# Two gated self-attention layers, the second with max-pooled keys, on images

A Trainium2 kernel in raw Bass, and a series of changes to it. Each change is traced through the code, then its result is given.

For each of 4 images the kernel runs layer 0 over 8 query chunks of 32 key tiles, then layer 1 over 8 query chunks of 8 pooled key tiles. PE computes a score tile, ACT takes its exponential into a four-slot ring, GpSimd splits off the low part, and VectorE adds the tile into acc while PE multiplies it by the values. `make_plan` spreads the other jobs (projections, score maxima, row sums, scaling, pooling, residual adds) over the tile steps, most with a place inside their step and, where one is needed, a PSUM bank such as X0 or X1. Every engine walks the same plan in its own stream. Counting semaphores order them: a `full` and `free` pair for each bank, with `USE` numbering the bank's jobs in plan order, and counters such as `acc_done`, `psums_ready` and `low_sums` for the running sums.

## The inputs

The reference program's inputs, by name, type and shape:

~~~text
x: float32 [4, 256, 64, 64]
L0_conv_Wq: float32 [32, 256]
L0_conv_bq: float32 [32]
L0_conv_Wk: float32 [32, 256]
L0_conv_bk: float32 [32]
L0_conv_Wv: float32 [256, 256]
L0_conv_bv: float32 [256]
L0_conv_gamma: float32 [1]
L1_conv_theta_w: float32 [32, 256]
L1_conv_theta_b: float32 [32]
L1_conv_phi_w: float32 [32, 256]
L1_conv_phi_b: float32 [32]
L1_conv_g_w: float32 [128, 256]
L1_conv_g_b: float32 [128]
L1_conv_out_w: float32 [256, 128]
L1_conv_out_b: float32 [256]
L1_conv_gamma: float32 [1]
~~~

## The kernel

This version passes the check below. Parts that the changes do not touch are left out, as marked.

~~~python
from collections import namedtuple
from contextlib import ExitStack
import concourse.bass as bass
from concourse import mybir
B, C, N = 4, 256, 4096
P = 128
DK = C // 8
DV = C // 2
CT = C // P
R3 = 3 * DK
CH = 512
NCH = N // CH
SUBS = CH // P
IMG_W = 64
PW = IMG_W // 2
KT = (N // P, N // 4 // P)
KC = (N // CH, N // 4 // CH)
VT = (CT, 1)
WCOLS = 2 * P + C + DV
W_KQ, W_V, W_G = (0, P), 2 * P, 2 * P + C
COL_KQ, COL_BV, COL_BG, COL_BO, COL_G0, COL_G1 = (0, 1), 2, 4, 5, 7, 8
NCOLS = 9
PHASE = NCH * KT[0], NCH * KT[1]
IMAGE = sum(PHASE)
TILES = B * IMAGE
RING = 4
SRING = 3
AHEAD, SPLIT_AHEAD, SUM_AHEAD = 3, 2, 2
QSLOTS = 12
ASLOTS, PSLOTS = 4, 2
X0, X1, Y, S0, S1, S2, O0, A = range(8)
Job = namedtuple("Job", "name l b c k")
Entry = namedtuple("Entry", "place job")
def tile_no(l, b, n, t=0):
    return b * IMAGE + l * PHASE[0] + n * KT[l] + t
def tile_at(g):
    b, r = divmod(g, IMAGE)
    l = int(r >= PHASE[0])
    n, t = divmod(r - l * PHASE[0], KT[l])
    return l, b, n, t
def chunk_no(l, b, n):
    return (2 * b + l) * NCH + n
def chunk_before(l, b, n):
    k = chunk_no(l, b, n) - 1
    return (k // NCH % 2, k // (2 * NCH), k % NCH) if k >= 0 else None
def wide(l, b, n):
    return l == 0 and n < NCH - 1
def gated(l, b):
    return l == 1 or b == 0
def begin_step(h, ahead):
    l, b, _, _ = tile_at(h)
    return max(h - ahead, tile_no(l, b, 0) if gated(l, b) else 0)
def begun_at(g, ahead):
    return [h for h in range(g, min(g + ahead + 1, TILES)) if begin_step(h, ahead) == g]
def make_plan():
    before, during, bank = {}, {}, {}
    def on(job, at):
        bank[job] = at
        return job
    def maxima(l, b, n, kc, sub, at):
        return on(Job("ST", l, b, n, kc * SUBS + sub), at)
    def project0(b, c, banks):
        k, v0, v1 = banks
        return (on(Job("K0", 0, b, c, 0), k), Job("K0L", 0, b, c, 0),
                on(Job("V0", 0, b, c, 0), v0), Job("V0L", 0, b, c, 0),
                on(Job("V0", 0, b, c, 1), v1), Job("V0L", 0, b, c, 1))
    def rounding(l, b, c):
        return [Job("X", l, b, c, 0)] + [Job("XL", l, b, c, k) for k in range(CT)]
    def put(g, place, *jobs):
        for job in jobs:
            during.setdefault(g, []).append(Entry(place, job))
    turn = [X1, Y, S0, S1, S2]
    st_turn = [X0, O0, A]
    begin = [*rounding(0, 0, 0), *rounding(0, 0, 1)]
    for c in range(NCH):
        k, kl, v0, vl0, v1, vl1 = project0(0, c, [turn[(3 * c + i) % len(turn)] for i in range(3)])
        st = [maxima(0, 0, 0, c - 1, s, st_turn[(4 * c + s) % 3]) for s in range(SUBS)] if c else []
        begin += st[:2] + [k, v0, kl] + st[2:] + [vl0, v1, vl1]
        if c + 2 < NCH:
            begin += rounding(0, 0, c + 2)
    begin += [maxima(0, 0, 0, NCH - 1, s, (X0, O0, A, X1)[s]) for s in range(SUBS)]
    begin.append(on(Job("M", 0, 0, 0, 0), X0))
    before[0] = begin
    for b in range(B):
        more = b + 1 < B
        for n in range(NCH):
            g = tile_no(0, b, n)
            prev = chunk_before(0, b, n)
            if prev is not None:
                if wide(*prev):
                    for k in range(SUBS):
                        put(g + 1 + k, 1, Job("R", *prev, k))
                    put(g + 1 + SUBS, 1, Job("D2", *prev, 0))
                else:
                    put(g, 1, on(Job("D2", *prev, 0), X1))
                if prev[0] == 0:
                    c, h = prev[2], g + 1 + SUBS
                    put(h + 1, 1, Job("N", *prev, 0))
                    put(h + 3, 1, Job("N", *prev, 1))
                    put(h + 5, 1, Job("X", 1, b, c, 0))
                    put(h + 6, 1, Job("XL", 1, b, c, 0))
                    put(h + 8, 1, Job("XL", 1, b, c, 1))
                    put(h + 10, 1, on(Job("K1", 1, b, c, 0), X1))
                    put(h + 11, 1, Job("K1K", 1, b, c, 0), Job("K1Q", 1, b, c, 0))
                    put(h + 12, 1, Job("K1M", 1, b, c, 0), Job("K1L", 1, b, c, 0))
                    put(h + 13, 3, on(Job("G1", 1, b, c, 0), X1))
                    put(h + 15, 1, on(Job("T1", 1, b, c, 0), X1))
                    put(h + 16, 1, Job("T1L", 1, b, c, 0))
                else:
                    for k in range(CT):
                        put(g + 3 + 2 * k, 1, on(Job("Z", *prev, k), X1))
                        put(g + 3 + 1 + 2 * k, 1, Job("ZA", *prev, k))
            put(g + 22, 1, Job("XB", 0, b, n, 0))
            if n + 1 < NCH:
                steps = sorted([(t, 3 if t else 1, X0) for t in range(26) if t not in (3, 6)]
                               + [(t, 1, X1) for t in (8, 11, 14, 18 if n else 17, 22, 23, 24, 25)], key=lambda e: e[:2])
                for i, (t, place, at) in enumerate(steps):
                    put(g + t, place, maxima(0, b, n + 1, i // SUBS, i % SUBS, at))
                put(g + 27, 1, Job("M", 0, b, n + 1, 0))
            else:
                for i, (t, place, at) in enumerate([(t, 3, X0) for t in range(28)]):
                    put(g + t, place, maxima(1, b, i // SUBS, 0, i % SUBS, at))
                if more:
                    for c in range(2):
                        put(g + 20 + 5 * c, 1, Job("X", 0, b + 1, c, 0))
                        put(g + 21 + 5 * c, 1, Job("XL", 0, b + 1, c, 0))
                        put(g + 23 + 5 * c, 1, Job("XL", 0, b + 1, c, 1))
            if wide(0, b, n):
                put(g + KT[0] - SUM_AHEAD, 3, Job("PL", 0, b, n, 0))
            if wide(0, b, n):
                put(g + KT[0], 1, on(Job("D1", 0, b, n, 0), X1))
            else:
                put(g + KT[0] - 1, 2, on(Job("D1", 0, b, n, 0), X1))
        last, c = (0, b, NCH - 1), NCH - 1
        d2 = on(Job("D2", *last, 0), X0)
        k1, g1 = on(Job("K1", 1, b, c, 0), X0), on(Job("G1", 1, b, c, 0), S0)
        t1 = on(Job("T1", 1, b, c, 0), S0)
        st = [maxima(1, b, 0, 1, s, (X1, Y, S1, S2)[s]) for s in range(SUBS)]
        m0 = on(Job("M", 1, b, 0, 0), X1)
        add = [Job("N", *last, k) for k in range(CT)]
        rnd = rounding(1, b, c)
        k1k, k1q, k1m, k1l = (Job(name, 1, b, c, 0) for name in ("K1K", "K1Q", "K1M", "K1L"))
        t1l = Job("T1L", 1, b, c, 0)
        if more:
            k0, k0l, v00, v00l, v01, v01l = project0(b + 1, 0, (S1, Y, S0))
            k1_, k1_l, v10, v10l, v11, v11l = project0(b + 1, 1, (S2, X1, S1))
            k2, k2l, v20, v20l, v21, v21l = project0(b + 1, 2, (O0, Y, X1))
            before[tile_no(1, b, 0)] = [
                d2, k0, v00, *add, v01, *rnd, k0l, v00l, v01l, k1_, v10, k1_l, v10l, v11, v11l,
                k1, *rounding(0, b + 1, 2), k1k, g1, k1m, t1, *rounding(0, b + 1, 3), *st, k2, v20, m0,
                k1q, k1l, t1l, k2l, v20l]
        else:
            before[tile_no(1, b, 0)] = [d2, *add, *rnd, k1, k1k, g1, k1m, t1, *st, m0, k1q, k1l, t1l]
        for n in range(NCH):
            g = tile_no(1, b, n)
            if n:
                prev = (1, b, n - 1)
                put(g, 1, on(Job("D2", *prev, 0), X0))
                for k in range(CT):
                    put(g + 2 + 2 * k, 3, on(Job("Z", *prev, k), X0))
                    put(g + 2 + 1 + 2 * k, 3, Job("ZA", *prev, k))
                if n + 1 < NCH:
                    put(g, 1, Job("M", 1, b, n + 1, 0))
                if n in (4, 5):
                    for i in range(2):
                        put(g + 5 + i, 1, maxima(1, b, NCH - 1, 0, 2 * (n - 4) + i, X1))
            else:
                for s in range(SUBS):
                    put(g + s, 3, maxima(1, b, 1, 1, s, X0))
                put(g + 5, 1, Job("M", 1, b, 1, 0))
            put(g + KT[1] - 1, 2, on(Job("D1", 1, b, n, 0), X0))
            if n + 2 < NCH:
                for s, (t, place) in enumerate(((4, 3), (5, 3), (6, 3), (7, 3))):
                    put(g + t, place, maxima(1, b, n + 2, 1, s, Y))
            if more:
                if n < NCH - 1:
                    for s, (t, place, at) in enumerate(((2, 3, Y), (3, 3, Y), (5, 3, X0), (6, 3, X0))):
                        put(g + t, place, maxima(0, b + 1, 0, n, s, at))
                if n == NCH - 2:
# ... lines 180 to 183 left out
        if more:
# ... lines 185 to 190 left out
            for c in range(3, NCH):
                k, kl, v0, vl0, v1, vl1 = project0(b + 1, c, (X1, X1, X1))
                put(g + k_at[c], 3, k)
                put(g + k_at[c] + 2, 1, kl)
# ... lines 195 to 202 left out
    tail = (1, B - 1, NCH - 1)
    end = [on(Job("D2", *tail, 0), X0)]
    end += [on(Job("Z", *tail, k), (X0, X1)[k]) for k in range(CT)] + [Job("ZA", *tail, k) for k in range(CT)]
    for entries in during.values():
        entries.sort(key=lambda e: e.place)
    return before, during, end, bank
BEFORE, DURING, END, BANK = make_plan()
def job_order():
    for g in range(TILES):
        for job in BEFORE.get(g, ()):
            yield job
        for entry in DURING.get(g, ()):
            yield entry.job
    for job in END:
        yield job
USE, USES = {}, [0] * 8
ROUND, HIGH = {}, {}
LAST_READ = []
ROW_OF = {}
for _job in job_order():
# ... lines 223 to 225 left out
    if _job.name == "X":
        ROUND[_job] = len(ROUND)
        LAST_READ.append(Job("G1", 1, _job.b, _job.c, 0) if _job.l else Job("V0", 0, _job.b, _job.c, 1))
    if _job.name in ("M", "D2") and _job not in BANK and not (_job.name == "D2" and wide(*_job[1:4])):
        ROW_OF[_job] = sum(j.name == _job.name for j in ROW_OF)
    if _job.name in ("K0", "V0", "K1Q", "K1K", "T1"):
        HIGH[_job] = len(HIGH)
LAST_MAX, LAST_ON_Y, LAST_ON = {}, {}, {}
# ... lines 234 to 238 left out
for _g, _jobs in BEFORE.items():
    for _job in _jobs:
        if _job in BANK and BANK[_job] >= S0:
            LAST_ON[_g, BANK[_job]] = _job
def build(nc, x_d, w_d, wo_d, cols_d, y_d):
    f32, f32r = mybir.dt.float32, mybir.dt.float32r
    ALU, ACT, AX = mybir.AluOpType, mybir.ActivationFunctionType, mybir.AxisListType
# ... lines 246 to 248 left out
    spill_v = nc.dram_tensor("spill", [B, C, N], f32, kind="Internal").ap().rearrange("b (t p) n -> p (b t) n", p=P)
    ctx = ExitStack()
    with ctx:
        def sb(name, shape, dt=f32):
            return ctx.enter_context(nc.sbuf_tensor(name, shape, dt))
        def pb(name):
            return ctx.enter_context(nc.psum_tensor(name, [P, CH], f32))
        def sem(name):
            return ctx.enter_context(nc.semaphore(name))
# ... lines 258 to 310 left out
        def chunk(n):
            return slice(n * CH, (n + 1) * CH)
        def q_slot(l, b, n):
            return chunk_no(l, b, n) % QSLOTS
        def image0(b, n):
            return b * NCH + n
        def a_slot(l, b, n):
            k = chunk_no(l, b, n)
            return k % ASLOTS, k // ASLOTS
        def x_of(b, c):
            p = image0(b, c)
            if p < ASLOTS:
                return xa[p], xa_in[p], 16
            p -= ASLOTS
            return xp[p % PSLOTS], xp_in[p % PSLOTS], 16 * (p // PSLOTS + 1)
        def wait(eng, sem_, value):
            if value > 0:
                eng.wait_ge(sem_, value)
        def wait_full(eng, job):
            eng.wait_ge(full[BANK[job]], USE[job] + 1)
        def wait_free(eng, job):
            eng.wait_ge(free[BANK[job]], USE[job] + 1)
        def wait_scaled(eng, l, b, c):
            wait_free(eng, Job("D1" if wide(l, b, c) else "D2", l, b, c, 0))
        KQ_K, KQ_Q, NM = slice(0, 2 * DK), slice(2 * DK, R3), slice(R3, R3 + 2)
        Q_PAD = slice(2 * DK, P)
# ... lines 337 to 339 left out
        def _(sp):
            def load_p(p):
                b, c = divmod(p, NCH)
                dst, loaded, _ = x_of(b, c)
                sp.dma_start(dst[:, :, :], x_v[:, b * CT:(b + 1) * CT, chunk(c)]).then_inc(loaded, 16)
            def load_a(l, b, n):
                slot, _ = a_slot(l, b, n)
                source = spill_v if l else x_v
                sp.dma_start(xa[slot][:, :, :], source[:, b * CT:(b + 1) * CT, chunk(n)]).then_inc(xa_in[slot], 16)
            def store_a(l, b, n):
                slot, turn = a_slot(l, b, n)
                target = y_v if l else spill_v
                if l:
                    sp.wait_ge(y_ready, CT * image0(b, n) + CT)
                else:
                    sp.wait_ge(x1_ready, CT * image0(b, n) + CT)
                sp.dma_start(target[:, b * CT:(b + 1) * CT, chunk(n)], xa[slot][:, :, :]).then_inc(xa_out[slot], 16)
            def reload(l, b, n):
                nxt = chunk_no(l, b, n) + ASLOTS
                if nxt < B * 2 * NCH:
                    slot, turn = a_slot(l, b, n)
                    sp.wait_ge(xa_out[slot], 16 * (turn + 1))
                    if l == 0:
                        sp.wait_ge(xl_ready, CT * ROUND[Job("X", 1, b, n, 0)] + CT)
                    load_a(nxt // NCH % 2, nxt // (2 * NCH), nxt % NCH)
            def entry(job):
                name, l, b, c, k = job
                row = chunk_no(l, b, c)
                if name in ("N", "ZA") and k == CT - 1:
                    store_a(l, b, c)
                elif name == "XL" and l == 1 and k == CT - 1:
                    reload(0, b, c)
                elif name == "M" and job in ROW_OF:
                    i = ROW_OF[job]
                    sp.wait_ge(nm_turn, i + 1)
                    row = queries[NM, q_slot(l, b, c), :].bitcast(f32).rearrange("h (s i r) -> h s i r", i=SUBS, r=DK)
                    for q in range(SUBS):
                        sp.dma_start(row[:, :, q, :], nm_turned[q * DK:q * DK + 2 * SUBS, :]).then_inc(nm_in, 16)
# ... lines 378 to 380 left out
            with nc.allow_non_contiguous_dma(reason="rows of one value per partition"):
                for g in range(TILES):
# ... lines 383 to 386 left out
                    for e in DURING.get(g, ()):
                        entry(e.job)
                        if e.job.name == "ZA" and e.job.k == CT - 1:
                            late.setdefault(g + 2, []).append(e.job)
                for job in END:
# ... lines 392 to 395 left out
        def _(pool):
# ... lines 397 to 404 left out
            def split_prob(h):
                i = h % RING
                pool.wait_ge(ph_ready, h + 1)
                wait(pool, av_done, h - RING + 1)
                nc.gpsimd.tensor_tensor(out=prob_l[:, i, :], in0=prob[:, i, :], in1=prob_h[:, i, :].bitcast(f32),
                                        op=ALU.subtract).then_inc(pl_ready, 1)
            def entry(job):
                name, l, b, c, k = job
                if name == "XL":
                    r = ROUND[Job("X", l, b, c, 0)]
                    src = xa[a_slot(0, b, c)[0]] if l else x_of(b, c)[0]
                    pool.wait_ge(xh_ready, r + 1)
                    nc.gpsimd.tensor_tensor(out=xl[r % 2][:, k, :], in0=src[:, k, :],
                                            in1=xh[r % 2][:, k, :].bitcast(f32),
                                            op=ALU.subtract).then_inc(xl_ready, 1)
                elif name == "N":
                    slot, _ = a_slot(0, b, c)
                    pool.wait_ge(xb_ready, CT * image0(b, c) + CT)
                    if k == 0:
                        pool.wait_ge(normed, image0(b, c) + 1)
                    else:
                        wait_scaled(pool, 0, b, c)
                    nc.gpsimd.tensor_tensor(out=xa[slot][:, k, :], in0=osb[:, k, :], in1=xa[slot][:, k, :],
                                            op=ALU.add).then_inc(x1_ready, 1)
                elif name == "ZA":
                    slot, turn = a_slot(1, b, c)
                    pool.wait_ge(xa_in[slot], 16 * (turn + 1))
                    wait_free(pool, Job("Z", 1, b, c, k))
                    nc.gpsimd.tensor_tensor(out=xa[slot][:, k, :], in0=zc[:, k, :], in1=xa[slot][:, k, :],
                                            op=ALU.add).then_inc(y_ready, 1)
            for g in range(TILES):
                for job in BEFORE.get(g, ()):
                    entry(job)
                for h in begun_at(g, SPLIT_AHEAD):
                    split_prob(h)
                for e in DURING.get(g, ()):
# ... lines 441 to 444 left out
        def _(act):
            act.dma_start(w_sb, w_v).then_inc(w_in, 16)
            act.dma_start(wo[:, :], wo_d).then_inc(cols_in, 16)
            act.dma_start(cols[:, :], cols_d).then_inc(cols_in, 16)
            act.wait_ge(cols_in, 32)
            for ct in range(CT):
                nc.scalar.activation(gbv[:, ct:ct + 1], cols[:, COL_BV + ct:COL_BV + ct + 1], ACT.Copy,
                                     scale=cols[:, COL_G0:COL_G0 + 1]).then_inc(act_setup, 1)
            def load_p(p):
                b, c = divmod(p, NCH)
                dst, loaded, _ = x_of(b, c)
                act.dma_start(dst[:, :, :], x_v[:, b * CT:(b + 1) * CT, chunk(c)]).then_inc(loaded, 16)
            def exps(h):
                i, s = h % RING, h % SRING
                act.wait_ge(s_full, h + 1)
                wait(act, pl_ready, h - RING + 1)
                wait(act, acc_done, h - RING + 1)
                nc.scalar.activation(prob[:, i, :], s_ps[s][:, :], ACT.Exp).then_inc(p_ready, 1)
                wait(act, av_done, h - RING + 1)
                nc.scalar.activation(prob_h[:, i, :], s_ps[s][:, :], ACT.Exp).then_inc(ph_ready, 1)
            def copy_o(l, b, n):
                act.wait_ge(av_done, tile_no(l, b, n, KT[l] - 1) + 1)
                prev = chunk_before(l, b, n)
                if prev is not None:
                    if prev[0] == 0:
                        act.wait_ge(x1_ready, CT * image0(*prev[1:]) + CT)
                    else:
                        wait_scaled(act, *prev)
                nc.scalar.activation(osb[:, 0, :], o_ps[0][:, :], ACT.Copy).then_inc(o_act, 1)
            def copy_acc(l, b, n):
                prev = chunk_before(l, b, n)
                if prev is not None:
                    wait_full(act, Job("D1", *prev, 0))
                act.wait_ge(acc_done, tile_no(l, b, n, KT[l] - 1) + 1)
                if not wide(l, b, n):
                    wait(act, y_ready, CT * (image0(b, n) - 1) + 1 if l and n else CT * NCH * b)
                nc.scalar.activation(psums[:, :] if wide(l, b, n) else zc[:, 0, :], acc[:, :],
                                     ACT.Copy).then_inc(psums_ready, 1)
            def biased(l, dst, src, rows):
                return nc.scalar.activation(dst, src, ACT.Identity, bias=cols[rows, COL_KQ[l]:COL_KQ[l] + 1])
            def entry(job):
                name, l, b, c, k = job
                bank = aux[BANK[job]] if job in BANK else None
                if name == "X":
                    r = ROUND[job]
                    if l:
                        src = xa[a_slot(0, b, c)[0]]
                        act.wait_ge(x1_ready, CT * image0(b, c) + CT)
                    else:
                        src, loaded, count = x_of(b, c)
                        act.wait_ge(loaded, count)
                    if r >= 2:
                        wait_full(act, LAST_READ[r - 2])
                    nc.scalar.activation(xh[r % 2][:, :, :], src[:, :, :], ACT.Copy).then_inc(xh_ready, 1)
                elif name == "XB":
                    slot, turn = a_slot(0, b, c)
                    act.wait_ge(xa_in[slot], 16 * (turn + 1))
                    if image0(b, c) < ASLOTS:
                        act.wait_ge(xl_ready, CT * ROUND[Job("X", 0, 0, c, 0)] + CT)
                    for ct in range(CT):
                        nc.scalar.activation(xa[slot][:, ct, :], xa[slot][:, ct, :], ACT.Identity,
                                             bias=gbv[:, ct:ct + 1]).then_inc(xb_ready, 1)
                elif name in ("K0", "K1Q"):
                    q = queries[:, q_slot(l, b, c), :]
                    if l:
                        job = Job("K1", 1, b, c, 0)
                        bank = aux[BANK[job]]
                    wait_full(act, job)
                    if l == 0:
                        biased(0, keys[0][KQ_K, chunk(c)], bank[KQ_K, :], KQ_K)
                    biased(l, q[Q_PAD, :], bank[Q_PAD, :], Q_PAD)
                    biased(l, q[0:DK, :], bank[KQ_Q, :], KQ_Q).then_inc(high_ready, 1)
                elif name == "K1K":
                    act.wait_ge(ppool_ready, image0(b, c) + 1)
                    biased(1, keys[1][KQ_K, c * P:(c + 1) * P], ppool[:, :], KQ_K).then_inc(high_ready, 1)
                elif name == "V0":
                    wait_full(act, job)
                    at = c * SUBS + 2 * k
                    nc.scalar.activation(vh[0][:, at:at + 2, :], bank[:, :].rearrange("p (t m) -> p t m", t=2),
                                         ACT.Copy).then_inc(high_ready, 1)
                    p = image0(b, c) + PSLOTS
                    if k == 1 and ASLOTS + PSLOTS <= p < B * NCH:
                        load_p(p)
                elif name == "T1":
                    wait_full(act, job)
                    nc.scalar.activation(vh[1][:, c, :], bank[:, 0:P], ACT.Copy).then_inc(high_ready, 1)
                elif name == "Z":
                    j = image0(b, c)
                    wait(act, y_ready, CT * (j - 1) + k + 1)
                    wait_full(act, Job("D1", 1, b, c, 0))
                    wait_full(act, job)
                    nc.scalar.activation(zc[:, k, :], bank[:, :], ACT.Identity, bias=cb[:, k:k + 1],
                                         scale=cols[:, COL_G1:COL_G1 + 1]).then_inc(free[BANK[job]], 1)
            act.wait_ge(act_setup, 2)
            act.wait_ge(dve_setup, 4)
            for g in range(TILES):
                l, b, n, t = tile_at(g)
                if t == 0 and g:
                    copy_o(*chunk_before(l, b, n))
                for job in BEFORE.get(g, ()):
                    entry(job)
                if t == KT[l] - SUM_AHEAD:
                    copy_acc(l, b, n)
                for h in begun_at(g, AHEAD):
                    exps(h)
                for e in DURING.get(g, ()):
                    entry(e.job)
            copy_o(1, B - 1, NCH - 1)
            for job in END:
                entry(job)
        @block.vector
        def _(dve):
            nc.vector.memset(keys[0][R3:P, :].bitcast(f32), 1.0)
            nc.vector.memset(keys[1][R3:P, :].bitcast(f32), 1.0)
            dve.wait_ge(w_in, 16)
            nc.vector.tensor_copy(wh[:, :, :], w_sb).then_inc(dve_setup, 1)
            dve.wait_ge(dve_setup, 1)
            nc.vector.tensor_tensor(out=wl[:, :, :], in0=w_sb, in1=wh[:, :, :].bitcast(f32),
                                    op=ALU.subtract).then_inc(dve_setup, 1)
            dve.wait_ge(cols_in, 32)
            dve.wait_ge(pool_setup, 2)
            nc.vector.tensor_copy(ident_r[:, :], ident[:, :])
            dve.wait_ge(pe_setup, 1)
            nc.vector.tensor_tensor(out=cb[:, :], in0=cols[:, COL_BO:COL_BO + CT], in1=aux[X0][:, 0:CT],
                                    op=ALU.add).then_inc(dve_setup, 1)
            dve.wait_ge(dve_setup, 3)
            nc.vector.tensor_scalar(cb[:, :], cb[:, :], cols[:, COL_G1:COL_G1 + 1], None,
                                    ALU.mult).then_inc(dve_setup, 1)
            def add_prob(h):
                l, b, n, t = tile_at(h)
                i = h % RING
                dve.wait_ge(p_ready, h + 1)
                if t == 0:
                    wait(dve, psums_ready, chunk_no(l, b, n))
                    prev = chunk_before(l, b, n)
                    if prev is not None and wide(*prev):
                        dve.wait_ge(low_sums, prev[1] * (NCH - 1) + prev[2] + 1)
                    if (h, A) in LAST_ON:
                        wait_free(dve, LAST_ON[h, A])
                elif t == 1:
                    nc.vector.tensor_tensor(out=acc[:, :], in0=prob[:, (h - 1) % RING, :], in1=prob[:, i, :],
                                            op=ALU.add).then_inc(acc_done, 2)
                else:
                    dve.wait_ge(acc_done, h)
                    nc.vector.tensor_tensor(out=acc[:, :], in0=prob[:, i, :], in1=acc[:, :],
                                            op=ALU.add).then_inc(acc_done, 1)
            def copy_o(b, n):
                dve.wait_ge(av_done, tile_no(0, b, n, KT[0] - 1) + 1)
                prev = chunk_before(0, b, n)
                if prev is not None:
                    if prev[0] == 0:
                        dve.wait_ge(x1_ready, CT * image0(*prev[1:]) + CT)
                    else:
                        wait_full(dve, Job("Z", *prev, CT - 1))
                nc.vector.tensor_copy(osb[:, 1, :], o_ps[1][:, :]).then_inc(o_dve, 1)
            def low(dst, src, scalar, hi):
                if scalar is None:
                    return nc.vector.tensor_tensor(out=dst, in0=src, in1=hi.bitcast(f32), op=ALU.subtract)
                return nc.vector.scalar_tensor_tensor(out=dst, in0=src, scalar=scalar, in1=hi.bitcast(f32),
                                                      op0=ALU.add, op1=ALU.subtract)
            def pool_max(dst, src):
                return nc.vector.tensor_reduce(
                    out=dst.rearrange("p (h w) -> p h w", w=PW),
                    in_=src.rearrange("p (h a w b) -> p h w a b", a=2, b=2, w=PW), axis=AX.XY, op=ALU.max)
            chained = [0]
            def chain(ins):
                ins.then_inc(mx_chain, 1)
                chained[0] += 1
                dve.wait_ge(mx_chain, chained[0])
            def maximum(job):
                _, l, b, n, k = job
                bank = aux[BANK[job]]
                kc, sub = divmod(k, SUBS)
                dst = mx1[:, n, sub, kc:kc + 1] if l else mx0[:, sub, kc:kc + 1]
                wait_full(dve, job)
                ins = nc.vector.tensor_reduce(out=dst, in_=bank[:, :], axis=AX.X, op=ALU.max)
                if LAST_MAX[l, b, n] != job:
                    ins.then_inc(free[BANK[job]], 1)
                    return
                chain(ins)
                nm = bank[:, 0:SUBS]
                chain(nc.vector.tensor_reduce(out=nm, in_=mx1[:, n, :, :] if l else mx0[:, :, :], axis=AX.X,
                                              op=ALU.max, negate=True))
                rows = Job("M", l, b, n, 0)
                if rows in BANK:
                    hi, lo = nm_wide[:, :, R3], nm_wide[:, :, R3 + 1]
                else:
                    hi, lo = nm_cols[:, 0:SUBS], nm_cols[:, SUBS:2 * SUBS]
                chain(nc.vector.tensor_copy(hi, nm))
                nc.vector.tensor_tensor(out=lo, in0=nm, in1=hi.bitcast(f32), op=ALU.subtract).then_inc(free[BANK[job]], 1)
                if rows not in BANK:
                    dve.wait_ge(free[BANK[job]], USE[job] + 1)
                    wait(dve, nm_in, 16 * SUBS * ROW_OF[rows])
                    nc.vector.transpose(out=nm_turned[:, :], in_=nm_cols[:, :].bitcast(f32)).then_inc(nm_turn, 1)
            def entry(job):
                name, l, b, c, k = job
                bank = aux[BANK[job]] if job in BANK else None
                if name == "ST":
                    maximum(job)
                elif name == "M" and job in BANK:
                    wait_full(dve, job)
                    nc.vector.tensor_copy(queries[NM, q_slot(l, b, c), :], bank[NM, :]).then_inc(
                        free[BANK[job]], 1)
                elif name == "PL":
                    dve.wait_ge(psums_ready, chunk_no(l, b, c) + 1)
                    nc.vector.tensor_tensor(out=psums_l[:, :], in0=acc[:, :], in1=psums[:, :].bitcast(f32),
                                            op=ALU.subtract).then_inc(low_sums, 1)
                elif name == "D1" and not wide(l, b, c):
                    wait_full(dve, job)
                    nc.vector.reciprocal(rsum[:, :], bank[:, 0:SUBS]).then_inc(free[BANK[job]], 1)
                elif name == "R":
                    sums = Job("D1", l, b, c, 0)
                    bank = aux[BANK[sums]]
                    wait_full(dve, sums)
                    at = slice(k * P, (k + 1) * P)
                    nc.vector.reciprocal(bank[:, at], bank[:, at]).then_inc(inverted, 1)
                elif name == "D2":
                    if job in BANK:
                        wait_full(dve, job)
                        recip, done = bank, free[BANK[job]]
                    else:
                        sums = Job("D1", l, b, c, 0)
                        dve.wait_ge(inverted, SUBS * (b * (NCH - 1) + c + 1))
                        recip, done = aux[BANK[sums]], free[BANK[sums]]
                    dve.wait_ge(o_act, chunk_no(l, b, c) + 1)
                    prev = chunk_before(l, b, c)
                    if l == 0:
                        for ct in range(CT):
                            if ct == 1:
                                dve.wait_ge(o_dve, image0(b, c) + 1)
                            nc.vector.scalar_tensor_tensor(
                                out=osb[:, ct, :], in0=osb[:, ct, :], scalar=cols[:, COL_G0:COL_G0 + 1],
                                in1=recip[:, :], op0=ALU.mult, op1=ALU.mult).then_inc(
                                    normed if ct == 0 else done, 1)
                    else:
                        if prev[0] == 0:
                            dve.wait_ge(x1_ready, CT * image0(*prev[1:]) + CT)
                        else:
                            wait_full(dve, Job("Z", *prev, CT - 1))
                        nc.vector.tensor_tensor(out=osb[:, 1, :], in0=osb[:, 0, :], in1=recip[:, :],
                                                op=ALU.mult).then_inc(done, 1)
                elif name == "G1":
                    wait_full(dve, job)
                    prev = image0(b, c) - 1
                    if prev >= 0:
                        wait_full(dve, Job("T1", 1, prev // NCH, prev % NCH, 0))
                    pool_max(gpool[:, :], bank[:, :]).then_inc(free[BANK[job]], 1)
                elif name == "K1":
                    wait_full(dve, job)
                    prev = image0(b, c) - 1
                    if prev >= 0:
                        dve.wait_ge(high_ready, HIGH[Job("K1K", 1, prev // NCH, prev % NCH, 0)] + 1)
                        dve.wait_ge(key1_ready, prev + 1)
                    pool_max(ppool[:, :], bank[KQ_K, :]).then_inc(ppool_ready, 1)
                elif name == "K1M":
                    at = slice(c * P, (c + 1) * P)
                    dve.wait_ge(high_ready, HIGH[Job("K1K", 1, b, c, 0)] + 1)
                    dve.wait_ge(ppool_ready, image0(b, c) + 1)
                    low(keys[1][LK, at], ppool[K1, :], cols[K1, COL_KQ[1]:COL_KQ[1] + 1],
                        keys[1][K1, at]).then_inc(key1_ready, 1)
                elif name in ("K0L", "K1L"):
                    src_job = Job(name[:2], l, b, c, 0)
                    bank = aux[BANK[src_job]]
                    q = queries[:, q_slot(l, b, c), :]
                    if l == 0:
# ... lines 710 to 714 left out
                    low(q[LQ, :], bank[KQ_Q, :], cols[KQ_Q, COL_KQ[l]:COL_KQ[l] + 1],
                        q[KQ_Q, :]).then_inc(free[BANK[src_job]], 1)
                elif name == "V0L":
                    src_job = Job("V0", 0, b, c, k)
# ... lines 719 to 746 left out
        def _(pe):
# ... lines 748 to 754 left out
            def scores(h):
# ... lines 756 to 763 left out
                if (begin_step(h, AHEAD), S0 + h % SRING) in LAST_ON:
                    wait_free(pe, LAST_ON[begin_step(h, AHEAD), S0 + h % SRING])
                mm(s_ps[h % SRING][:, :], keys[l][:, t * P:(t + 1) * P], queries[:, q_slot(l, b, n), :],
                   start=True, stop=True).then_inc(s_full, 1)
            def value(parts, l, t, ct):
                return parts[l][:, t, ct * P:(ct + 1) * P]
# ... lines 770 to 793 left out
            def conv(dst, w0, width, r):
                first = True
                pe.wait_ge(xh_ready, r + 1)
                for kt in range(CT):
                    for w in (wh, wl):
                        mm(dst, w[:, kt, w0:w0 + width], xh[r % 2][:, kt, :], start=first, stop=False)
                        first = False
                for kt in range(CT):
                    pe.wait_ge(xl_ready, CT * r + kt + 1)
                    last = mm(dst, wh[:, kt, w0:w0 + width], xl[r % 2][:, kt, :], start=False, stop=kt == CT - 1)
                return last
            def entry(job):
# ... lines 806 to 835 left out
                elif name == "D2":
                    wait_free(pe, Job("D1", l, b, c, 0))
                    for s in range(SUBS):
                        last = mm(dst[:, s * P:(s + 1) * P], rsum[:, s:s + 1].broadcast_to([P, P]), ident[:, :],
# ... lines 840 to 868 left out
                def entries_at(place):
                    for e in entries:
                        if e.place == place:
                            entry(e.job)
# ... lines 873 to 888 left out
def kernel(x, L0_conv_Wq, L0_conv_bq, L0_conv_Wk, L0_conv_bk, L0_conv_Wv, L0_conv_bv, L0_conv_gamma,
# ... lines 890 to 894 left out
    def stacked(k, q, axis):
        return np.concatenate([np.asarray(k), np.asarray(k), np.asarray(q)], axis=axis)
    def padded(rows):
        return np.concatenate([rows, np.zeros((P - R3, C), np.float32)], axis=0)
# ... lines 899 to 917 left out
    ins = [nc.dram_tensor(k, a.shape, f32, kind="ExternalInput").ap() for k, a in arrays.items()]
    y = nc.dram_tensor("y", (B, C, N), f32, kind="ExternalOutput").ap()
# ... lines 920 to 923 left out
~~~

## The check

Each version is built for the chip and then run in the instruction-level simulator with its race detector on. The run must end, and the outputs must be finite and agree with the reference within bounds. A version can fail by a data race (a PSUM bank conflict among them), a semaphore race, a deadlock, NaN or inf, wrong values, a read of memory that it has not written, or a refusal by the build. The simulator fills memory that was never written with NaN and refuses most reads of bytes that still belong to an earlier tile.

## Change 1, to the kernel above

~~~diff
--- before.py
+++ after.py
@@ -512,7 +512,7 @@
                     wait_full(act, job)
                     if l == 0:
                         biased(0, keys[0][KQ_K, chunk(c)], bank[KQ_K, :], KQ_K)
-                    biased(l, q[Q_PAD, :], bank[Q_PAD, :], Q_PAD)
+                    biased(l, q[KQ_Q, :], bank[KQ_Q, :], KQ_Q)
                     biased(l, q[0:DK, :], bank[KQ_Q, :], KQ_Q).then_inc(high_ready, 1)
                 elif name == "K1K":
                     act.wait_ge(ppool_ready, image0(b, c) + 1)
@@ -531,7 +531,6 @@
                 elif name == "Z":
                     j = image0(b, c)
                     wait(act, y_ready, CT * (j - 1) + k + 1)
-                    wait_full(act, Job("D1", 1, b, c, 0))
                     wait_full(act, job)
                     nc.scalar.activation(zc[:, k, :], bank[:, :], ACT.Identity, bias=cb[:, k:k + 1],
                                          scale=cols[:, COL_G1:COL_G1 + 1]).then_inc(free[BANK[job]], 1)
@@ -543,10 +542,10 @@
                     copy_o(*chunk_before(l, b, n))
                 for job in BEFORE.get(g, ()):
                     entry(job)
+                for h in begun_at(g, AHEAD):
+                    exps(h)
                 if t == KT[l] - SUM_AHEAD:
                     copy_acc(l, b, n)
-                for h in begun_at(g, AHEAD):
-                    exps(h)
                 for e in DURING.get(g, ()):
                     entry(e.job)
             copy_o(1, B - 1, NCH - 1)
~~~

The change narrows one write to queries from Q_PAD to KQ_Q, removes the D1 wait from Z, and runs copy_acc after exps within a step. Two things are to be checked: whether every row of queries that scores reads, up to P, has been written with a finite value, and whether Z writes zc[:, 0, :] only after the D1 matmuls have read it.

The printed writers of a `queries` slot are these. ACT now fills `q[KQ_Q, :]`, rows 64 to 95, and `q[0:DK, :]`, rows 0 to 31. `low(q[LQ, :], bank[KQ_Q, :], ...)` fills 32 rows, the height of its source, and M fills `NM`, rows 96 and 97. That makes 32 + 32 + 32 + 2 = 98 rows of 128; `Q_PAD` had reached row 127. `scores` hands `queries[:, q_slot(l, b, n), :]` to the matmul, all 128 partitions, so from tile 0 on it reads rows 98 to 127 unwritten. The matching key rows are set to 1.0, so on a chip leftover bytes would also enter every score.

The second place holds. VectorE's reciprocal waits for D1's `full` before raising its `free`, PE's D2 starts with `wait_free(pe, Job("D1", l, b, c, 0))`, and Z's matmuls come later in PE's stream. The Trainium skill's page "TensorE: Matmul & The Clock Gate" states that matmuls complete in program order, so Z's `wait_full(act, job)` covers D1's read. The unwritten rows are met long before any Z.

Verdict: it reads memory that it has not written, or goes out of bounds.

Result: the version read memory that it had not written, or went out of bounds.

~~~text
RuntimeError: Attempt to read data for sbuf tensor queries (id: 14) accessed memory that's partially uninitialized
~~~

## Change 2, to the kernel above

~~~diff
--- before.py
+++ after.py
@@ -112,8 +112,8 @@
                         put(g + 3 + 1 + 2 * k, 1, Job("ZA", *prev, k))
             put(g + 22, 1, Job("XB", 0, b, n, 0))
             if n + 1 < NCH:
-                steps = sorted([(t, 3 if t else 1, X0) for t in range(26) if t not in (3, 6)]
-                               + [(t, 1, X1) for t in (8, 11, 14, 18 if n else 17, 22, 23, 24, 25)], key=lambda e: e[:2])
+                steps = sorted([(t, 3 if t else 1, X0) for t in range(25) if n == 0 or t not in (3, 6)]
+                               + [(t, 1, X1) for t in ((8, 9, 11, 13, 14) if n else (8, 11, 14)) + (22, 23, 24, 25)], key=lambda e: e[:2])
                 for i, (t, place, at) in enumerate(steps):
                     put(g + t, place, maxima(0, b, n + 1, i // SUBS, i % SUBS, at))
                 put(g + 27, 1, Job("M", 0, b, n + 1, 0))
@@ -581,7 +581,9 @@
                         dve.wait_ge(low_sums, prev[1] * (NCH - 1) + prev[2] + 1)
                     if (h, A) in LAST_ON:
                         wait_free(dve, LAST_ON[h, A])
-                elif t == 1:
+                    if l:
+                        nc.vector.tensor_copy(acc[:, :], prob[:, i, :]).then_inc(acc_done, 1)
+                elif t == 1 and l == 0:
                     nc.vector.tensor_tensor(out=acc[:, :], in0=prob[:, (h - 1) % RING, :], in1=prob[:, i, :],
                                             op=ALU.add).then_inc(acc_done, 2)
                 else:
~~~

The change gives the layer 0 ST maxima separate X0 and X1 steps for n == 0 and later n, and starts the layer 1 acc with a copy at t == 0. Two things are to be checked: whether both forms of steps hold 32 entries clear of the other X1 jobs, and whether the copy follows every earlier read of acc and keeps acc_done at one per tile.

For `n == 0` the list holds 25 entries on X0 and 3 + 4 on X1; for later n it holds 23 and 5 + 4. Both make 32, so `i // SUBS` and `i % SUBS` name each pair once. At `n == 0` the X1 steps 8, 11, 14 and 22 to 25 all occur in the version it starts from, so X1 keeps its job order with only step 17 removed. For n from 1 to 6, X1 carries D1 from step 0 to D2 at 5, K1 from 15 to K1L at 17, G1 at 18, and T1 from 20 to T1L at 21. Steps 8, 9, 11, 13, 14 and 22 to 25 lie between these.

The copy stands behind `wait(dve, psums_ready, chunk_no(l, b, n))`, so `copy_acc` has read acc for every earlier chunk. PL's last read is covered by the `low_sums` wait of 7b + 7 that opens chunk (0, b, 7). Layer 1 now adds 1 at each of 8 tiles; layer 0 adds 0 + 2 + 30 = 32. After tile h of layer 1 `acc_done` is h + 1, so the copy satisfies `dve.wait_ge(acc_done, h)` at `t == 1`.

Verdict: it passes the check.

Result: the version passed the check.

## Change 3, to the kernel above

~~~diff
--- before.py
+++ after.py
@@ -112,8 +112,8 @@
                         put(g + 3 + 1 + 2 * k, 1, Job("ZA", *prev, k))
             put(g + 22, 1, Job("XB", 0, b, n, 0))
             if n + 1 < NCH:
-                steps = sorted([(t, 3 if t else 1, X0) for t in range(26) if t not in (3, 6)]
-                               + [(t, 1, X1) for t in (8, 11, 14, 18 if n else 17, 22, 23, 24, 25)], key=lambda e: e[:2])
+                steps = sorted(([(t, 3 if t else 1, X0) for t in range(25)]
+                         + [(t, 1, X1) for t in (8, 11, 14, 22, 23, 24, 25)]), key=lambda e: e[:2])
                 for i, (t, place, at) in enumerate(steps):
                     put(g + t, place, maxima(0, b, n + 1, i // SUBS, i % SUBS, at))
                 put(g + 27, 1, Job("M", 0, b, n + 1, 0))
~~~

The change puts the layer 0 ST maxima on X0 at place 1 of step 0 and place 3 of steps 1 to 24 and on X1 at seven steps, dropping the X1 step at 17 or 18. Two things are to be checked: whether the 32 maxima avoid the other X1 jobs and finish on X1 before M and D1, and whether the maximum at place 1 of step 0 leaves PE and DVE without a circular wait.

The list has 25 entries on X0 and 7 on X1, 32 in all, so each kc and sub pair occurs once. The X1 steps 8, 11, 14 and 22 to 25, all at place 1, occur in the version it starts from for every n; X1 loses one job and gains none. For n from 1 to 6 they miss D1 to D2 (steps 0 to 5), K1 to K1L (15 to 17), G1 (18) and T1 to T1L (20 to 21). The last maximum, `(25, 1, X1)`, writes nm into X1 and raises `free` after the `lo` subtraction, ahead of M at step 27 and D1 at step 32.

`3 if t else 1` enters step 0 at place 1. There D1 of the previous wide chunk was put first, so PE reaches it before the maximum. Its sums come from `copy_acc` and PL in step 30 of that chunk, which VectorE passes before it waits for this maximum's `full`. X0's previous maximum was freed in step 24 of that chunk. Each X0 maximum, the new steps 3 and 6 included, is filled by PE and freed by VectorE in one entry, so neither waits on a later job of the other.

Verdict: it passes the check.

Result: the version passed the check.
